# A change to a kernel

A Trainium2 kernel in raw Bass. Each change is traced through the code before it is run; then its result is given, and at the end why.

## The inputs

From the reference program:

~~~python
kernel_name = 'mk_early_fusion_d1_tok_img768_r4_b605f3'
~~~

The reference program's inputs, by name, type and shape:

~~~text
x: float32 [32, 3, 96, 96]
txt: float32 [32, 128, 192]
L0_tok_ln_gamma: float32 [3840]
L0_tok_ln_beta: float32 [3840]
L0_tok_W: float32 [192, 3840]
L0_tok_b: float32 [192]
L0_attn_w_key: float32 [512, 192]
L0_attn_w_value: float32 [512, 192]
L0_attn_w_query: float32 [512, 192]
L0_attn_w_gate: float32 [8, 192]
L0_attn_w_out: float32 [192, 512]
L0_ffn_norm_w: float32 [192]
L0_ffn_router_w: float32 [8, 192]
L0_ffn_gate_w: float32 [8, 384, 192]
L0_ffn_up_w: float32 [8, 384, 192]
L0_ffn_down_w: float32 [8, 192, 384]
~~~

## The kernel

This version passes the check below. Parts that the changes do not touch are left out, as marked.

~~~python
import itertools
from contextlib import ExitStack
import concourse.bass as bass
from concourse import mybir
ALU = mybir.AluOpType
ACT = mybir.ActivationFunctionType
AX = mybir.AxisListType
F32 = mybir.dt.float32
F32R = mybir.dt.float32r
BF16 = mybir.dt.bfloat16
I32 = mybir.dt.int32
U32 = mybir.dt.uint32
P = 128
B = 32
D = 192
DH = 96
GRID = 6
NPATCH = GRID * GRID
CH = 3
PARTS = 5
PFEAT = 16 * 16 * PARTS * CH
SEQ = 164
TQ = 4
TILES = SEQ // TQ
PTILES = NPATCH // TQ
CHUNK = 16
HEAD_S = 3 * CHUNK
CT_TILES = CHUNK // TQ
CHUNKS = -(-SEQ // CHUNK)
NH = 8
DK = 64
SPAD = CHUNKS * CHUNK
NE = 8
DE = 384
FC = DE // P
REGION = TILES * P + P
SLOTS = TILES * 2 + NE - 1
TAB = SLOTS + 2
D1 = P
D2 = D - P
LN_EPS = 1e-5
RMS_EPS = 1e-6
DECAY = 0.95
WRITE = 0.1
C_KEY, C_TOK = 0, CHUNKS
C_MASK = C_TOK + TILES
C_STAT = C_MASK + CHUNK
C_EXP = C_STAT + 24
C_SLOT = C_EXP + NE
C_DEST = C_SLOT + TAB
C_PAD = C_DEST + TILES
C_EPS = C_PAD + 2
C_SEL = C_EPS + 2
C_PICK = C_SEL + TQ
C_ONE = C_PICK + CHUNK
C_ALL = C_ONE + 2
WCOLS = 30
Q_GATE, Q_NORM, Q_GB = 0, 2 * P, 2 * P + 2
Q_ALL = Q_GB + 2 * WCOLS
EARLY = (0, 1, 2, 5, 6)
LATE = (3, 4, 7, 8)
DROW = D + 3
TOKENS = B * SEQ
GROUP = 4
LOADS = (0, 1, 2, 4, 8, 12, 16, 20, 24, 28, 32, 36, 40, 41)
XC = D + NE
AC = XC + NE
DOWN_UNITS = 4
UNITS = DOWN_UNITS + 3 * NE
RING = 3
PATCH_BANK = (0, 1, 5, 6)
PROJ_BANK = (4, 7, 2, 3)
LN_GROUPS = (range(9, 17), range(17, 25), range(25, 33), range(33, 41), EARLY, LATE)
NORMED = tuple(t for g in LN_GROUPS for t in g)
XBUF = 3
TURNS = 2 * CHUNKS
class Steps:
    def __init__(self, eng, sem):
        self.eng, self.sem, self.base, self.n = eng, sem, 0, 0
    def mark(self, ins):
        self.n += 1
        return ins.then_inc(self.sem, 1)
    def wait(self):
        self.eng.wait_ge(self.sem, self.base + self.n)
    def wait_apart(self):
        self.wait()
        self.eng.nop(nofuse=True)
    def link(self, ins):
        self.mark(ins)
        self.wait()
def build(nc, pixels, bands, text, W, bias, attn_w, par, norm_w, router_w, gu_w, down_w, consts, out):
    with ExitStack() as ctx:
        ctx.enter_context(nc.allow_non_contiguous_dma("small transposed parameters"))
        base0 = nc.sbuf_base + (-nc.sbuf_base) % 64
        top = [base0]
        def at(name, shape, dt, offset):
            return nc.alloc_sbuf_tensor_at(name, shape, dt, offset=offset)
        def room(nbytes):
            a = top[0]
            top[0] = a + nbytes + (-nbytes) % 32
            assert top[0] <= nc.sbuf_usable_end, top[0]
            return a
        def sb(name, shape, dt=F32):
            n = 4 if dt != BF16 else 2
            for s in shape[1:]:
                n *= s
            return at(name, shape, dt, room(n))
        def sem(name):
            return ctx.enter_context(nc.semaphore(name))
        r_w = room(NE * 3 * 2 * DE * 4 + NE * FC * 2 * D * 4)
        r_hres = room(TILES * D * 4)
        r_kv = room(2 * 2 * CHUNKS * P * 4)
        r_gh = room(2 * 2 * NH * D * 4)
        imgT = at("imgT", [P, 8, 4, CH, P], F32, r_w)
        band = [at(f"band{i}", [P, CH, 16, 64], F32, r_w + 49152 + 12288 * i) for i in range(2)]
        wraw = at("wraw", [P, WCOLS, D], F32, r_gh)
        aw = at("aw", [P, 3584], F32, r_gh)
        wkT = aw[0:DH, 0:1024].rearrange("p (m f) -> p m f", m=2)
        wvT = aw[0:DH, 1024:2048].rearrange("p (m f) -> p m f", m=2)
        wq = aw[:, 2048:2816].rearrange("p (c d) -> p c d", d=D)
        woT = aw[:, 2816:3584].rearrange("p (c d) -> p c d", d=D)
        x0 = at("x0", [P, D], F32, r_gh + 14336)
        x0n = at("x0n", [P, D], F32, r_gh + 15104)
        x0T = at("x0T", [DH, 2, SPAD], F32, r_gh + 15872)
        sqjunk = at("sqjunk", [P, CH, 16, 32], BF16, r_gh + 17280 + 1536)
        k0T, v0T = (at(n, [P, 4, SPAD], F32, r_gh + 17280 + 2816 * i) for i, n in enumerate(("k0T", "v0T")))
        r_wd = r_w + NE * 3 * 2 * DE * 4
        wa = at("wa", [P, NE * 3 * 2 * DE], F32R, r_w)
        wa5 = wa[:].rearrange("p (e r w f) -> p e r w f", e=NE, r=3, w=2)
        wd = at("wd", [P, NE * FC * 2 * D], F32R, r_wd)
        wd4 = wd[:].rearrange("p (g h d) -> p g h d", h=2, d=D)
        ring = [at(f"ring{i}", [P, DE], F32, r_gh + 18688 + 1536 * i) for i in range(RING)]
        wcT = at("wcT", [P, 24, 193], F32, r_kv)
        rw8 = at("rw8", [NE, D], F32, r_kv + 18560)
        nw8 = at("nw8", [NE, D], F32, r_kv + 19328)
        biasr = at("biasr", [1, D], F32, r_kv + 20096)
        rowsb = at("rowsb", [2, 2, D], F32, r_kv + 20864)
        keysT = at("keysT", [DH, 2, CHUNKS, P], F32, r_kv)
        valsT = at("valsT", [DH, 2, CHUNKS, P], F32, r_kv + 2 * CHUNKS * P * 4)
        hres = at("hres", [P, TILES * D], F32, r_hres)
        sm = at("sm", [P, 512], F32, r_gh + 4096)
        arow = [at(f"arow{i}", [P, D], F32, r_gh + 6144 + 768 * i) for i in range(2)]
        crow = [at(f"crow{i}", [P, XC], F32, r_gh + 7680 + 800 * i) for i in range(2)]
        xfd = [at(f"xf{p}", [P, CT_TILES, DROW], F32, r_gh + 9280 + 3136 * p) for p in range(XBUF)]
        r_ffn = r_kv
        xh = [at(f"xh{i}", [P, 2 * P], F32R, r_ffn + 1024 * i) for i in range(2)]
        xl = [at(f"xl{i}", [P, 2 * P], F32R, r_ffn + 2048 + 1024 * i) for i in range(2)]
        sg = [at(f"sg{i}", [P, DE], F32, r_ffn + 4096 + 1536 * i) for i in range(2)]
        hh = [at(f"hh{i}", [P, DE], F32, r_ffn + 7168 + 1536 * i) for i in range(2)]
        hth = [at(f"hth{i}", [P, DE], F32R, r_ffn + 10240 + 1536 * i) for i in range(2)]
        htl = [at(f"htl{i}", [P, DE], F32R, r_ffn + 13312 + 1536 * i) for i in range(2)]
        ysb = [at(f"ysb{i}", [P, D], F32, r_ffn + 16384 + 768 * i) for i in range(2)]
        ylo = [at(f"ylo{i}", [P, D], F32, r_ffn + 17920 + 768 * i) for i in range(2)]
        yall = at("yall", [P, TILES * 2 * D], F32, r_w)
        r_fix = top[0]
        top[0] = r_gh
        tab = sb("tab", [P, 2, TAB], I32)
        slotf = sb("slotf", [P, 3, TAB])
        tabf = sb("tabf", [P, TAB, NE])
        ct = sb("ct", [P, 8, NE])
        cti = sb("cti", [P, 2, NE], I32)
        wts = sb("wts", [P, TILES * 2])
        esum = sb("esum", [P, TILES])
        dest = sb("dest", [P, SLOTS], U32)
        assert top[0] <= r_gh + 6144
        top[0] = r_fix
        cst = sb("cst", [P, C_ALL])
        ident = sb("ident", [P, P])
        ltri = sb("ltri", [P, P], BF16)
        onesb = sb("onesb", [P, P], BF16)
        scb = sb("scb", [P, 2, D])
        sumwb, constb = scb[:, 0, :], scb[:, 1, :]
        onesf = sb("onesf", [P, P])
        qpar = sb("qpar", [P, Q_ALL])
        wgR = qpar[0:DH, Q_GATE:Q_NORM].rearrange("p (m f) -> p m f", m=2)
        nwab = qpar[:, Q_NORM:Q_GB]
        gb = qpar[:, Q_GB:Q_ALL].rearrange("p (c k) -> p c k", k=2)
        selr = sb("selr", [P, 2, PTILES + 3, TQ])
        wqm = sb("wqm", [P, 4])
        rwm = sb("rwm", [NE, 1])
        rwsc = sb("rwsc", [DH, 2, NE])
# ... lines 182 to 204 left out
        r_xT0 = room(4096)
        xT = [at("xT0", [DH, 2, 512], F32, r_xT0), at("xT1", [DH, 2, 512], F32, r_gh)]
        tmp = [at(f"tmp{i}", [P, D], F32, r_xT0 + 2048 + 768 * i) for i in range(2)]
        zrow = sb("zrow", [P, DROW])
# ... lines 209 to 216 left out
        disp = nc.dram_tensor("disp", [(NE + 1) * REGION, DROW], F32, kind="Internal").ap()
        ydram = nc.dram_tensor("ydram", [2 * TOKENS + 4 * P, D], F32, kind="Internal").ap()
        bank = [ctx.enter_context(nc.psum_tensor(f"bank{i}", [P, 512], F32)) for i in range(5)]
        pair = ctx.enter_context(nc.psum_tensor("pair", [P, 1024], F32))
        bank += [pair[:, 0:512], pair[:, 512:1024]]
        bank.append(ctx.enter_context(nc.psum_tensor("bank7", [P, 512], F32)))
        pair4 = pair[:].rearrange("p (k w) -> p k w", k=2)[:, :, 0:2 * AC].rearrange("p k (j w) -> p k j w", j=2)
        RK = 2 * AC
# ... lines 225 to 229 left out
        s_rawd, s_rawm = sem("raw_down_in"), [sem(f"raw_main_in{e}") for e in range(NE)]
        s_rawr = [sem(f"raw_rest_in{i}") for i in range(RING)]
        s_pool = sem("pool_steps")
        s_dve, s_act = sem("dve_steps"), sem("act_steps")
# ... lines 234 to 236 left out
        s_router = sem("router_centred")
        s_sq = sem("squares")
        s_pat, s_patout, s_pv, s_psd = sem("patch_mm"), sem("patch_read"), sem("patch_var"), sem("patch_std")
        s_ptok = sem("patch_tokens")
        s_v0, s_sd0, s_x0n, s_x0t, s_x0T = (sem(n) for n in ("var0", "std0", "x0_norm", "x0T_mm", "x0T_out"))
        s_wqc, s_rw8, s_h1, s_zpad = sem("queries_centred"), sem("router_in"), sem("text_normed"), sem("pads_zeroed")
        s_rsel, s_pick, s_head = sem("selection_ready"), sem("selection_mm"), sem("selection_out")
        s_k0, s_k0out, s_k0head, s_v0head = (sem(n) for n in ("projection_mm", "projection_out", "key_head_out", "value_head_out"))
        s_kv, s_kvout, s_vvout, s_g8, s_g8out, s_gs, s_kgr = (sem(n) for n in (
            "kv_mm", "keys_out", "vals_out", "gate_mm", "gate_out", "gate_picked", "gate_ready"))
        s_v1, s_sd1, s_r1 = sem("var1"), sem("std1"), sem("rstd1")
        s_t, s_xT = sem("xT_mm"), sem("xT_out")
        s_sc, s_sm = sem("scores_mm"), sem("scores_masked")
        s_rt, s_rows = sem("rows_mm"), sem("rows_out")
        s_o, s_h2, s_z, s_nu, s_ns, s_st0 = (sem(n) for n in (
            "attn_mm", "h2_ready", "router_sums", "state_mm", "state_ready", "state_zeroed"))
        s_v2, s_sd2, s_s2, s_xf = sem("var2"), sem("std2"), sem("rstd2"), sem("xf_ready")
        s_e, s_pf, s_pos, s_upd = (sem(n) for n in ("onehots", "prefix_mm", "positions", "residual_ready"))
        s_scat = [[sem(f"scattered{p}_{j}") for j in range(4)] for p in range(XBUF)]
        s_hi, s_lo, s_cnt = sem("expert_high"), sem("expert_low"), sem("counts_ready")
        s_cread, s_tab, s_zf = sem("counts_mm"), sem("table"), sem("tail_zeroed")
        s_xs = [sem(f"xs_in{i}") for i in range(2)]
        s_ys = [sem(f"y_stored{i}") for i in range(2)]
        s_xst, s_xh, s_xlo, s_gu, s_sg, s_hh = (sem(n) for n in (
            "xsT_mm", "xsT_high", "xsT_low", "gate_up_mm", "silu", "hidden"))
        s_ht, s_hth, s_htl, s_dn, s_y = (sem(n) for n in (
            "hiddenT_mm", "hiddenT_high", "hiddenT_low", "down_mm", "y_ready"))
        s_ylo = sem("down_low_out")
        s_exp, s_w, s_dest, s_dnow = (sem(n) for n in (
            "softmax_exp", "weights_ready", "result_rows", "result_rows_copied"))
        s_yg = [sem(f"results_in{i}") for i in range(len(LOADS) - 1)]
        s_fin, s_out = sem("final_ready"), [sem("out_stored_sp"), sem("out_stored_act")]
        y_rows = ydram[0:2 * TOKENS, :].rearrange("(p n k) d -> p n (k d)", n=TILES, k=2)
        out_q = out.rearrange("b (n q) d -> q b n d", q=TQ)
        hres3 = hres.rearrange("p (n d) -> p n d", d=D)
        block = ctx.enter_context(nc.Block())
        def seat(h):
            return NH // 2 * (h % 2) + h // 2
        def wcol(dr):
            return 6 * (dr + 1) + (0, 0, 3, 6)[dr + 1]
        def pipeline(eng, step, parts, ahead, peel=0):
            first, last = -max(ahead), SLOTS - 1 - min(ahead)
            lo = -min(ahead) + (-min(ahead)) % 2 + peel
            n = (SLOTS - max(ahead) - lo) // 2
            def there(k):
                return "".join(p for p, a in zip(parts, ahead) if 0 <= k + a < SLOTS)
            for k in range(first, lo):
                step(k, k % 2, there(k))
            with eng.Fori(0, n) as i:
                for b in range(2):
                    step(2 * i + (lo + b), b)
            for k in range(lo + 2 * n, last + 1):
                step(k, k % 2, there(k))
        def of_group(row, g):
            if g < 4:
                return row[:, LN_GROUPS[g][0]:LN_GROUPS[g][-1] + 1]
            if g == 4:
                return row[:, 0:7]
            names = "p (a b) q -> p a b q" if len(row.shape) == 3 else "p (a b) -> p a b"
            return row[:, 3:11].rearrange(names, b=4)[:, :, 0:2]
        def nt(c):
            return min(CT_TILES, TILES - CT_TILES * c)
        def scattered(c):
            return 32 * (c // XBUF)
        def unit(n):
            k = n - DOWN_UNITS
            return None if k < 0 else (k // 3, k % 3)
        def turn_units(t):
            return range(t * UNITS // TURNS, (t + 1) * UNITS // TURNS)
        def load_results(eng, g):
            t, n = LOADS[g], LOADS[g + 1] - LOADS[g]
            eng.dma_start(yall[:, 2 * D * t:2 * D * (t + n)].rearrange("p (n w) -> p n w", n=n),
                          y_rows[:, t:t + n, :]).then_inc(s_yg[g], 16)
        def store_results(eng, side):
            for t in range(0, TILES, GROUP):
                n = min(GROUP, TILES - t)
                eng.wait_ge(s_fin, t + n)
                for q in (2 * side, 2 * side + 1):
                    eng.dma_start(out_q[q][:, t:t + n, :], hres3[32 * q:32 * q + 32, t:t + n, :]).then_inc(s_out[side], 16)
        head_bank = (bank[0][:, 0:4 * HEAD_S], bank[2][:, P:P + 4 * HEAD_S])
        @block.sync
        def _(sp):
# ... lines 319 to 338 left out
            for e in range(NE):
                sp.dma_start(wa5[:, e, 1].bitcast(F32), gu_w[0:P, e]).then_inc(s_rawm[e], 16)
            sp.wait_ge(s_kv, 4 * NH)
            for r in range(2 * NE):
                if r >= RING:
                    sp.wait_ge(s_lo, DOWN_UNITS + 3 * ((r - RING) // 2) + (r - RING) % 2 + 2)
                for half in range(2):
                    sp.dma_start(ring[r % RING][64 * half:64 * half + 64, :], gu_w[P:D, r // 2, r % 2]).then_inc(s_rawr[r % RING], 16)
            sp.dma_start(disp[NE * REGION:NE * REGION + P, :], zrow[:]).then_inc(s_zf, 16)
            sp.wait_ge(s_cnt, 1)
            for e in range(NE):
                n = sp.value_load(cti[0:1, 1, e:e + 1], min_val=0, max_val=TILES * P)
                sp.dma_start(disp[bass.ds(n + e * REGION, P), :], zrow[:]).then_inc(s_zf, 16)
            sp.wait_ge(s_zf, 16 * (NE + 1))
            sp.wait_ge(s_tab, 1)
            for p in range(XBUF):
                for j in range(4):
                    n = len([c for c in range(p, CHUNKS, XBUF) if 4 * c + j < TILES])
                    sp.wait_ge(s_scat[p][j], 32 * n)
            def load_slot(s, b, first=False):
                if not first:
                    sp.wait_ge(s_xst, s - 1)
                    sp.wait_ge(s_dest, s - 1)
                row = sp.value_load(tab[0:1, 0, bass.ds(s, 1)], min_val=0, max_val=NE * REGION)
                sp.dma_start(xs[b][:, 0:D], disp[bass.ds(row, P), 0:D]).then_inc(s_xs[b], 16)
                sp.dma_start(xs[b][:, D:2 * P + 3], disp[bass.ds(row, P), D1:DROW]).then_inc(s_xs[b], 16)
            load_slot(0, 0, True)
            load_slot(1, 1, True)
            with sp.Fori(0, SLOTS // 2 - 1) as i:
                for b in range(2):
                    load_slot(2 * i + 2 + b, b)
            if SLOTS % 2:
                load_slot(SLOTS - 1, 0)
            for b in range(2):
                sp.wait_ge(s_ys[b], 16 * ((SLOTS + 1 - b) // 2))
            for g in range(0, len(LOADS) - 1, 2):
                load_results(sp, g)
# ... lines 376 to 379 left out
        def _(act):
# ... lines 381 to 387 left out
            def square(out, src, k):
                nc.scalar.activation(out, src, ACT.Square, accum_out=sc[:, k // 12, k % 12:k % 12 + 1]).then_inc(s_sq, 1)
                act.wait_ge(s_sq, next(square_n))
            def squares(p):
                i, j = p // 3, p % 3
                lines = (0, 1) if i == 0 else (i + 1,)
                if j == 0:
                    for b in lines:
                        act.wait_ge(s_band[b], 16)
                for b in lines:
                    square(sqjunk[:], band[b % 2][:, :, :, 16 * j:16 * j + 32], 12 * j + 3 * b + 1)
                square(sqjunk[:, :, 0:8, 0:16], band[i % 2][:, :, 8:16, 16 * j + 8:16 * j + 24], 12 * j + 3 * i + 2)
                square(sqjunk[:, :, 0:8, 0:16], band[(i + 1) % 2][:, :, 0:8, 16 * j + 8:16 * j + 24], 12 * j + 3 * i + 3)
            def projection(n):
                act.wait_ge(s_k0, n + 1)
                to = (k0T, v0T)[n // 2]
                nc.scalar.copy(to[:, 2 * (n % 2):2 * (n % 2) + 2, HEAD_S:SPAD],
                               bank[PROJ_BANK[n]][:, 0:2 * (SPAD - HEAD_S)].rearrange("p (k s) -> p k s", k=2)).then_inc(s_k0out, 1)
# ... lines 406 to 408 left out
            def std_text(g):
                act.wait_ge(s_v1, g + 1)
                nc.scalar.activation(of_group(std1, g), of_group(mvt[:, :, 1], g), ACT.Sqrt,
                                     bias=cst[:, C_EPS:C_EPS + 1]).then_inc(s_sd1, 1)
            def add_norm(g):
                act.wait_ge(s_r1, g + 1)
                for t in LN_GROUPS[g]:
                    nc.scalar.activation(hres3[:, t, :], hres3[:, t, :], ACT.Identity, scale=a1[:, t:t + 1],
                                         bias=b1[:, t:t + 1]).then_inc(s_h1, 1)
# ... lines 418 to 433 left out
            def keys(h):
                act.wait_ge(s_kv, h + 1)
                nc.scalar.copy(keysT[:, :, 3:CHUNKS, CHUNK * seat(h):CHUNK * seat(h) + CHUNK],
                               bank[4 + h % 4][0:DH, 0:2 * (SPAD - HEAD_S)].rearrange("p (m c s) -> p m c s", m=2, s=CHUNK)
                               ).then_inc(s_kvout, 1)
# ... lines 439 to 450 left out
            nc.scalar.preload_act_table_set("sqrt_and_others")
            def xT_out(c, half):
                act.wait_ge(s_t, 2 * c + half + 1)
                if c >= 2:
                    act.wait_ge(s_nu, c - 1)
                w = P * min(2, nt(c) - 2 * half)
                nc.scalar.copy(xT[c % 2][:, :, 256 * half:256 * half + w],
                               bank[1][0:DH, :].rearrange("p (m s) -> p m s", m=2)[:, :, 0:w]).then_inc(s_xT, 1)
# ... lines 459 to 464 left out
            def rows(c):
                act.wait_ge(s_rt, c + 1)
                if c >= 2:
                    act.wait_ge(s_nu, c - 1)
                nc.scalar.activation(crow[c % 2][:], bank[7][:, D:D + XC], ACT.Copy,
                                     scale=kgate[:, c:c + 1]).then_inc(s_rows, 1)
                nc.scalar.copy(arow[c % 2][:], bank[7][:, 0:D]).then_inc(s_rows, 1)
            def state_out(c):
                act.wait_ge(s_nu, c)
                nc.scalar.copy(nst[c % 2][:, :, 0:XC], bank[4][0:DH, 0:2 * XC].rearrange("p (m d) -> p m d", m=2)
                               ).then_inc(s_ns, 1)
            def std2(c):
                act.wait_ge(s_v2, c + 1)
                v = mv2[:, 0:nt(c), 1]
                nc.scalar.activation(sq[:, 0, 0:nt(c)], v, ACT.Sqrt, bias=cst[:, C_EPS:C_EPS + 1])
                nc.scalar.activation(sq[:, 1, 0:nt(c)], v, ACT.Sqrt, scale=1.0 + RMS_EPS,
                                     bias=cst[:, C_EPS + 1:C_EPS + 2]).then_inc(s_sd2, 1)
            def norm2(c):
                act.wait_ge(s_s2, c + 1)
                n, x = nt(c), c % XBUF
                if c >= XBUF:
                    for j in range(n):
                        act.wait_ge(s_scat[x][j], scattered(c))
                nc.scalar.copy(xfd[x][:, 0:n, D + 1:DROW],
                               cst[:, C_DEST + 4 * c:C_DEST + 4 * c + n].unsqueeze(2).to_broadcast([P, n, 2]))
                nc.scalar.copy(xfd[x][:, 0:n, D], idxf[:, 8 * c:8 * c + 2 * n].rearrange("p (j k) -> p j k", k=2)[:, :, 0])
                for j in range(n):
                    nc.scalar.activation(xfd[c % XBUF][:, j, 0:D], hres3[:, 4 * c + j, :], ACT.Identity,
                                         scale=rs[:, c, 1, j:j + 1], bias=bb[:, c, 1, j:j + 1]).then_inc(s_xf, 1)
            def add_norm2(c):
                for j in range(nt(c)):
                    t = hres3[:, 4 * c + j, :]
                    nc.scalar.activation(t, t, ACT.Identity, scale=a2[:, c, j:j + 1],
                                         bias=bb[:, c, 0, j:j + 1]).then_inc(s_upd, 1)
            def high(n):
                if unit(n) is None:
# ... lines 501 to 503 left out
                    ins = nc.scalar.copy(wd4[:, g, 0, :], wd4[:, g, 1, :].bitcast(F32))
                else:
                    e, k = unit(n)
                    if k == 0:
                        act.wait_ge(s_rawm[e], 16)
                        ins = nc.scalar.activation(wa5[:, e, 0], wa5[:, e, 1].bitcast(F32), ACT.Copy, scale=nwab[:, 0:1])
                    else:
                        r = 2 * e + k - 1
                        act.wait_ge(s_rawr[r % RING], 32 * (r // RING + 1))
                        ins = nc.scalar.activation(wa5[:, e, 2, k - 1], ring[r % RING][:], ACT.Copy, scale=nwab[:, 1:2])
                ins.then_inc(s_hi, 1)
            act.wait_ge(s_kgr, 1)
# ... lines 516 to 542 left out
            def step(k, b, parts="xsht"):
# ... lines 544 to 546 left out
                if "s" in parts:
                    act.wait_ge(s_gu, k + 2)
                    nc.scalar.activation(sg[1 - b][:], bank[2 * (1 - b)][:, 0:DE], ACT.Silu).then_inc(s_sg, 1)
                if "h" in parts:
                    act.wait_ge(s_ht, k + 1)
                    nc.scalar.copy(hth[b][:], bank[4][:, 0:DE]).then_inc(s_hth, 1)
                if "t" in parts:
                    o = 1 - b
                    act.wait_ge(s_dn, k)
                    if not isinstance(k, int) or k > 2:
                        act.wait_ge(s_y, k - 2)
                    nc.scalar.copy(ylo[o][:], bank[6 + o][:, D:2 * D]).then_inc(s_ylo, 1)
            pipeline(act, step, "xsht", (2, 1, 0, -1), peel=2)
            for b in range(2):
                act.wait_ge(s_ys[b], 16 * ((SLOTS + 1 - b) // 2))
            for g in range(1, len(LOADS) - 1, 2):
                load_results(act, g)
            store_results(act, 1)
        @block.gpsimd
        def _(pool):
            pool.memset(onesf[:], 1.0).then_inc(s_pool, 1)
            pool.memset(ident[:], 0.0).then_inc(s_pool, 1)
            pool.memset(onesb[:], 1.0).then_inc(s_pool, 1)
            pool.memset(ltri[:], 1.0).then_inc(s_pool, 1)
            pool.wait_ge(s_pool, 4)
            pool.affine_select(out=ident[:], in_=ident[:], compare_op=ALU.not_equal, fill=1.0, base=0,
                               pattern=[[-1, P]], channel_multiplier=1)
            pool.affine_select(out=ltri[:], in_=ltri[:], compare_op=ALU.is_gt, fill=0.0, base=0,
                               pattern=[[1, P]], channel_multiplier=-1).then_inc(s_cons, 1)
            def scatter(c):
                pool.wait_ge(s_pos, c + 1)
                for j in range(nt(c)):
                    pool.wait_ge(s_xf, 4 * c + j + 1)
                    pool.nop(nofuse=True)
                    for k in range(2):
                        pool.indirect_dma_start(disp, bass.IndirectOffsetOnAxis(
                            ap=posu[c % XBUF][:, 2 * j + k:2 * j + k + 1], axis=0), xfd[c % XBUF][:, j, :], None
                            ).then_inc(s_scat[c % XBUF][j], 16)
            for c in range(CHUNKS):
                scatter(c)
            def store(k, b):
                pool.wait_ge(s_y, k + 1)
                pool.tensor_copy(dnow[b][:], dest[:, bass.ds(k, 1)]).then_inc(s_dnow, 1)
                pool.wait_ge(s_dnow, k + 1)
                pool.nop(nofuse=True)
                pool.indirect_dma_start(ydram, bass.IndirectOffsetOnAxis(ap=dnow[b][:], axis=0),
                                        ysb[b][:], None).then_inc(s_ys[b], 16)
            with pool.Fori(0, SLOTS // 2) as i:
                for b in range(2):
                    store(2 * i + b, b)
            if SLOTS % 2:
                store(SLOTS - 1, 0)
        @block.tensor
        def _(pe):
            pe.wait_ge(s_par, 16)
            for k in range(WCOLS):
                if k % 15 == 0:
                    pe.wait_ge(s_wraw[k // 15], 16)
                pe.matmul(bank[4][0:2, 0:D], gb[:, k, :], wraw[:, k, :], start=(k == 0), stop=False)
            pe.wait_ge(s_cst, 16)
            pe.wait_ge(s_bias, 16)
            pe.matmul(bank[4][0:2, 0:D], cst[0:1, C_ONE:C_ONE + 2], biasr[:], start=False, stop=True).then_inc(s_row, 1)
            def patch(p):
                i, j = p // 3, p % 3
                if p == 0:
                    pe.wait_ge(s_wprep, 1)
                    pe.wait_ge(s_img[0], 16)
                if j == 0:
                    pe.wait_ge(s_img[i + 1], 16)
                if p >= 4:
                    pe.wait_ge(s_patout, p - 3)
                for k in range(24):
                    dr, s, c = k // 6, k // 3 % 2, k % 3
                    ins = pe.matmul(bank[PATCH_BANK[p % 4]][:, 0:193], imgT[:, 2 * i + dr, j + s, c, :], wcT[:, k, :],
                                    start=(k == 0), stop=(k == 23))
                ins.then_inc(s_pat, 1)
            patch(0)
            pe.wait_ge(s_rowm, 1)
            pe.matmul(bank[4][:, 0:2 * D], onesf[0:2, :], rowsb[:].rearrange("p k d -> p (k d)"), start=True, stop=True
                      ).then_inc(s_spread, 1)
            pe.wait_ge(s_cons, 1)
# ... lines 628 to 631 left out
            def project(dst, w, hp, a, b):
                for m in range(2):
                    ins = pe.matmul(dst, w[:, m, P * hp:P * hp + P], x0T[:, m, a:b], start=(m == 0), stop=(m == 1))
                return ins
            def values_of(h, m, which):
                o = 64 * (h % 2)
                return ((wq, k0T), (woT, v0T))[which][0][o:o + 64, h // 2, DH * m:DH * m + DH]
            def text_kv(which, hp):
                w = SPAD - HEAD_S
                if hp >= 2:
                    pe.wait_ge((s_kvout, s_vvout)[which], 2 * hp - 2)
                elif which:
                    pe.wait_ge(s_kvout, 2 * hp + 6)
                for m in range(2):
                    for o in range(2):
                        ins = pe.matmul(bank[4 + 2 * (hp % 2) + o][0:DH, w * m:w * m + w], values_of(2 * hp + o, m, which),
                                        (k0T, v0T)[which][64 * o:64 * o + 64, hp, HEAD_S:SPAD], start=True, stop=True)
                        if m:
                            ins.then_inc(s_kv, 1)
            def head_kv(which, hp):
                for m in range(2):
                    for o in range(2):
                        ins = pe.matmul(bank[4 + 2 * which + o][0:DH, 192 * m:192 * m + 192].rearrange(
                                            "p (c f) -> p c f", c=3)[:, :, CHUNK * hp:CHUNK * hp + CHUNK],
                                        values_of(2 * hp + o, m, which), (k0T, v0T)[which][64 * o:64 * o + 64, hp, 0:HEAD_S],
                                        start=True, stop=True)
                        if m:
                            ins.then_inc(s_kv, 1)
            def turn(c, half):
                tiles = range(4 * c + 2 * half, 4 * c + min(nt(c), 2 * half + 2))
                pe.wait_ge(s_h1, 1 + max(NORMED.index(t) for t in tiles))
                if c or half:
                    pe.wait_ge(s_xT, 2 * c + half)
                for jj, t in enumerate(tiles):
                    for m in range(2):
                        ins = pe.transpose(bank[1][0:DH, 256 * m + P * jj:256 * m + P * jj + P],
                                           hres3[:, t, DH * m:DH * m + DH], ident[:])
                ins.then_inc(s_t, 1)
# ... lines 670 to 690 left out
            def pick(tiles):
                a, n = tiles[0], len(tiles)
                pe.matmul(x0sel[:, :, a:a + n, :], onesf[:, 0:DH], selr[:, 1, a:a + n].unsqueeze(1).to_broadcast([P, 2, n, TQ]),
                          start=True, stop=False)
                for t in tiles:
                    for m in range(2):
                        ins = pe.matmul(x0sel[:, m, t, :], hres3[:, t, DH * m:DH * m + DH], selr[:, 0, t, :],
                                        start=False, stop=(t == tiles[-1] and m == 1))
                return ins
            pe.wait_ge(s_rsel, 1)
# ... lines 701 to 707 left out
            pe.wait_ge(s_patout, 9)
            for which in range(2):
                for hp in range(4):
                    ins = project(head_bank[which][:, HEAD_S * hp:HEAD_S * hp + HEAD_S], (wkT, wvT)[which], hp, 0, HEAD_S)
                ins.then_inc(s_k0, 1)
            text_kv(1, 1)
# ... lines 714 to 718 left out
            text_kv(1, 3)
            for which in range(2):
                pe.wait_ge((s_k0head, s_v0head)[which], 1)
                pe.wait_ge(s_vvout, 6 + 2 * which)
                for hp in range(4):
                    head_kv(which, hp)
            def rows(c):
                if c:
                    pe.wait_ge(s_rows, 2 * c)
                for k in range(4):
                    pe.transpose(bank[7][:, DH * k:DH * k + DH], (keysT, valsT)[k // 2][:, k % 2, c, :], ident[0:DH, 0:DH])
                for m in range(2):
                    ins = pe.matmul(bank[7][:, 2 * D:2 * D + NE], valsT[:, m, c, :], rwsc[:, m, :],
                                    start=(m == 0), stop=(m == 1))
                ins.then_inc(s_rt, 1)
            def scores(c):
                w = P * nt(c)
                pe.wait_ge(s_xT, 2 * c + (nt(c) + 1) // 2)
                if c:
                    pe.wait_ge(s_sm, c)
                for m in range(2):
                    ins = pe.matmul(bank[0][:, 0:w], keysT[:, m, c, :], xT[c % 2][:, m, 0:w], start=(m == 0), stop=(m == 1))
                ins.then_inc(s_sc, 1)
            def past(c, j):
                o = bank[5 + j // 2][:, AC * (j % 2):AC * (j % 2) + AC]
                for m in range(2):
                    pe.matmul(o, xT[c % 2][:, m, P * j:P * j + P], nst[c % 2][:, m, :], start=(m == 0), stop=False)
            def present(c, j):
                o = bank[5 + j // 2][:, AC * (j % 2):AC * (j % 2) + XC]
                return pe.matmul(o, sm[:, P * j:P * j + P], crow[c % 2][:], start=False, stop=True)
            def ranks(c):
                pe.wait_ge(s_e, c + 1)
                o = bank[6][:, RK:RK + NE * nt(c)]
                pe.matmul(o, ltri[:], eb[:, :, 1:1 + nt(c)], start=True, stop=False)
                pe.matmul(o, onesb[:], ecs[:, :, 0:nt(c)], start=False, stop=True).then_inc(s_pf, 1)
            def state(c):
                pe.wait_ge(s_ns, c + 1)
                for m in range(2):
                    ins = pe.matmul(bank[4][0:DH, XC * m:XC * m + XC], arow[c % 2][:, DH * m:DH * m + DH], crow[c % 2][:],
                                    start=False, stop=True, skip_group_check=True)
                ins.then_inc(s_nu, 1)
            turn(0, 1)
# ... lines 761 to 796 left out
                    rows(c + 2)
                if c + 1 < CHUNKS:
                    scores(c + 1)
            pe.wait_ge(s_pos, CHUNKS - 1)
            ranks(CHUNKS - 1)
            pe.wait_ge(s_pos, CHUNKS)
            pe.matmul(bank[6][:, RK + 64:RK + 64 + NE], onesb[:], ecs[:, :, nt(CHUNKS - 1)], start=True, stop=True
                      ).then_inc(s_cread, 1)
            pe.wait_ge(s_lo, UNITS)
            pe.wait_ge(s_tab, 1)
            gate_reg = [pe.alloc_register(f"gate_expert{b}") for b in range(2)]
            down_reg = [pe.alloc_register(f"down_expert{b}") for b in range(2)]
            for b in range(2):
                pe.reg_load(gate_reg[b], tab[0:1, 1, b:b + 1])
                pe.reg_load(down_reg[b], tab[0:1, 1, b:b + 1])
            def step(k, b, parts="xght"):
                if "x" in parts:
                    pe.wait_ge(s_xs[b], 16 * (k - b + 4))
                    if not isinstance(k, int) or k >= -1:
                        pe.wait_ge(s_xlo, k + 2)
                    for m in range(2):
                        ins = pe.transpose(bank[5][:, P * m:P * m + P], xs[b][:, P * m:P * m + P], ident[:])
                    ins.then_inc(s_xst, 1)
                if "g" in parts:
                    o = 1 - b
                    e = pe.snap(gate_reg[o], min_val=0, max_val=NE - 1)
                    pe.wait_ge(s_xlo, k + 2)
                    for which in range(2):
                        high, low, rest = (wa[:, bass.ds(e * (6 * DE) + 2 * DE * r + DE * which, DE)] for r in range(3))
                        acc = bank[2 * o + which][:, 0:DE]
                        pe.matmul(acc, xh[o][:, 0:P], high, start=True, stop=False)
                        pe.matmul(acc, xh[o][:, 0:P], low, start=False, stop=False)
                        pe.matmul(acc, xl[o][:, 0:P], high, start=False, stop=False)
                        pe.matmul(acc, xh[o][:, P:2 * P], rest, start=False, stop=False)
                        ins = pe.matmul(acc, xl[o][:, P:2 * P], rest, start=False, stop=True)
                    ins.then_inc(s_gu, 1)
                if "h" in parts:
                    pe.wait_ge(s_hh, k + 1)
                    if not isinstance(k, int) or k >= 1:
                        pe.wait_ge(s_htl, k)
                    for c in range(FC):
                        ins = pe.transpose(bank[4][:, P * c:P * c + P], hh[b][:, P * c:P * c + P], ident[:])
                    ins.then_inc(s_ht, 1)
                if "t" in parts:
                    o = 1 - b
                    e = pe.snap(down_reg[o], min_val=0, max_val=NE - 1)
                    pe.wait_ge(s_htl, k)
                    for c in range(FC):
                        both = bass.ds(e * (FC * 2 * D) + c * 2 * D, 2 * D)
                        high = bass.ds(e * (FC * 2 * D) + c * 2 * D, D)
                        pe.matmul(bank[6 + o][:, 0:2 * D], hth[o][:, P * c:P * c + P], wd[:, both],
                                  start=(c == 0), stop=False)
                        ins = pe.matmul(bank[6 + o][:, 0:D], htl[o][:, P * c:P * c + P], wd[:, high],
                                        start=False, stop=(c == FC - 1))
                    ins.then_inc(s_dn, 1)
                if "g" in parts:
                    pe.reg_mov(down_reg[1 - b], gate_reg[1 - b])
                    if not isinstance(k, int) or k + 3 < TAB:
                        pe.reg_load(gate_reg[1 - b], tab[0:1, 1, bass.ds(k + 3, 1)])
            pipeline(pe, step, "xght", (2, 1, 0, -1))
        @block.vector
        def _(v):
# ... lines 859 to 909 left out
            def patch_out(p):
                i, j = p // 3, p % 3
                acc = bank[PATCH_BANK[p % 4]]
                v.wait_ge(s_sq, 4 * min(p + 1, 3) + 3 * max(0, p - 2))
                st.link(v.tensor_reduce(var, sc[:, j, 3 * i + 1:3 * i + 5], AX.X, ALU.add))
                st.link(v.tensor_scalar(var, var, 1.0 / PFEAT, LN_EPS, ALU.mult, ALU.add))
                v.wait_ge(s_pat, p + 1)
                st.link(v.tensor_scalar(mean, acc[:, D:D + 1], -1.0 / PFEAT, None, ALU.mult))
                st.link(v.tensor_tensor(q, mean, mean, ALU.mult))
                v.tensor_tensor(sd2[:, 16 + p:17 + p], var, q, ALU.subtract).then_inc(s_pv, 1)
                t = tmp[p % 2]
                v.scalar_tensor_tensor(out=t[:], in0=sumwb, scalar=mean, in1=acc[:, 0:D],
                                       op0=ALU.mult, op1=ALU.add).then_inc(s_patout, 1)
            def patch_norm(p):
# ... lines 924 to 935 left out
            def bn1(tiles, at):
                for t in tiles:
                    st.mark(v.bn_stats(stats[:, t - at, :], hres3[:, t, :]))
                st.wait_apart()
                for t in tiles:
                    ins = v.bn_aggr(mvt[:, t, :], stats[:, t - at, :])
                return ins
            def stats1(g):
                if g == 0:
                    v.wait_ge(s_txt, 16)
                bn1(LN_GROUPS[g], LN_GROUPS[g][0]).then_inc(s_v1, 1)
            def scale1(g):
# ... lines 948 to 953 left out
                if g < 4:
                    st.mark(ins)
                else:
                    st.link(ins)
                    shape = [P, 7, TQ] if g == 4 else [P, 2, 2, TQ]
# ... lines 959 to 1014 left out
            def vals(h):
                v.wait_ge(s_kv, NH + h + 1)
                v.tensor_copy(valsT[:, :, 3:CHUNKS, CHUNK * seat(h):CHUNK * seat(h) + CHUNK],
                              bank[4 + h % 4][0:DH, 0:2 * (SPAD - HEAD_S)].rearrange("p (m c s) -> p m c s", m=2, s=CHUNK)
                              ).then_inc(s_vvout, 1)
# ... lines 1020 to 1042 left out
            def mask(c):
                w = P * nt(c)
                v.wait_ge(s_sc, c + 1)
                v.tensor_tensor(sm[:, 0:w].rearrange("p (t b) -> p t b", b=B),
                                bank[0][:, 0:w].rearrange("p (t b) -> p t b", b=B),
                                cst[:, C_MASK:C_MASK + TQ * nt(c)].unsqueeze(2).to_broadcast([P, TQ * nt(c), B]),
                                ALU.mult).then_inc(s_sm, 1)
            def residual(c):
                for j in range(nt(c)):
                    n = 4 * c + j
                    if j % 2 == 0:
                        v.wait_ge(s_o, 2 * c + j // 2 + 1)
                    v.scalar_tensor_tensor(out=hres3[:, n, :], in0=pair4[:, j // 2, j % 2, 0:D], scalar=aD[:, n:n + 1],
                                           in1=hres3[:, n, :], op0=ALU.mult, op1=ALU.add).then_inc(s_h2, 1)
            def sums(c):
                a, b = -(-nt(c) // 2), min(2, nt(c))
                zz = z[:, 0:nt(c), :].rearrange("p (k j) e -> p k j e", k=a)
                st.link(v.tensor_tensor(zz, pair4[:, 0:a, 0:b, D:XC],
                                        aD[:, 4 * c:4 * c + nt(c)].rearrange("p (k j) -> p k j", k=a).unsqueeze(3)
                                        .to_broadcast([P, a, b, NE]), ALU.mult))
                v.tensor_tensor(zz, pair4[:, 0:a, 0:b, XC:AC], zz, ALU.add).then_inc(s_z, 1)
            def stats_2(c):
                v.wait_ge(s_h2, 4 * c + nt(c))
                for j in range(nt(c)):
                    st.mark(v.bn_stats(stats2[:, j, :], hres3[:, 4 * c + j, :]))
                st.wait_apart()
                for j in range(nt(c)):
                    ins = v.bn_aggr(mv2[:, j, :], stats2[:, j, :])
                ins.then_inc(s_v2, 1)
            def picks(c):
                n = nt(c)
                v.wait_ge(s_z, c + 1)
                if c:
                    st.mark(v.tensor_copy(eb[:, :, 0], ecs[:, :, 4]))
                v.nop(nofuse=True)
                t8 = top8[:, 32 * c:32 * c + 8 * n].rearrange("p (j e) -> p j e", e=8)
                for j in range(n):
# ... lines 1080 to 1103 left out
                                        .to_broadcast([P, n, 2, NE]), ALU.mult))
                st.link(v.tensor_reduce(rk, ohm[:, 0:16 * n].rearrange("p (a e) -> p a e", e=NE), AX.X, ALU.add))
                if c >= XBUF:
                    for j in range(n):
                        v.wait_ge(s_scat[x][j], scattered(c))
                v.scalar_tensor_tensor(out=posu[x][:, 0:2 * n], in0=fi, scalar=float(REGION), in1=rk,
                                       op0=ALU.mult, op1=ALU.add).then_inc(s_pos, 1)
            def scale2(c):
                n = nt(c)
                v.wait_ge(s_sd2, c + 1)
                st.link(v.reciprocal(rs[:, c, :, 0:n], sq[:, :, 0:n]))
                st.mark(v.tensor_scalar(a2[:, c, 0:n], rs[:, c, 0, 0:n], 1.0, None, ALU.add))
                v.scalar_tensor_tensor(out=bb[:, c, :, 0:n], in0=mv2[:, 0:n, 0].unsqueeze(1).to_broadcast([P, 2, n]),
                                       scalar=-1.0, in1=rs[:, c, :, 0:n], op0=ALU.mult, op1=ALU.mult).then_inc(s_s2, 1)
                v.wait_ge(s_s2, c + 1)
            def low(n):
                v.wait_ge(s_hi, n + 1)
                if unit(n) is None:
                    raw = wd4[:, 6 * n:6 * n + 6, 1, :]
                    ins = v.tensor_tensor(raw, raw.bitcast(F32), wd4[:, 6 * n:6 * n + 6, 0, :].bitcast(F32), ALU.subtract)
                else:
                    e, k = unit(n)
                    if k == 0:
                        raw = wa5[:, e, 1]
                        ins = v.scalar_tensor_tensor(out=raw, in0=raw.bitcast(F32), scalar=nwab[:, 0:1],
                                                     in1=wa5[:, e, 0].bitcast(F32), op0=ALU.mult, op1=ALU.subtract)
                    else:
                        both = wa5[64:P, e, 2, k - 1, :]
                        ins = v.scalar_tensor_tensor(out=both, in0=ring[(2 * e + k - 1) % RING][64:P, :], scalar=nwab[64:P, 1:2],
                                                     in1=both.bitcast(F32), op0=ALU.mult, op1=ALU.subtract)
                ins.then_inc(s_lo, 1)
            mask(0)
            for c in range(CHUNKS):
                for n in turn_units(2 * c):
                    low(n)
                residual(c)
                sums(c)
                picks(c)
                stats_2(c)
                if c + 1 < CHUNKS:
                    mask(c + 1)
                places(c)
                for n in turn_units(2 * c + 1):
                    low(n)
                scale2(c)
            v.wait_ge(s_cread, 1)
            cnt, til, cum, fst, one = (ct[:, k, :] for k in range(5))
            st.mark(v.memset(one, 1.0))
            st.mark(v.tensor_scalar(cnt, bank[6][:, RK + 64:RK + 64 + NE], float(P - 1), None, ALU.add))
            v.tensor_copy(cti[:, 1, :], bank[6][:, RK + 64:RK + 64 + NE]).then_inc(s_cnt, 1)
            st.wait()
            st.link(v.tensor_copy(cti[:, 0, :], cnt))
            st.link(v.tensor_scalar(cti[:, 0, :], cti[:, 0, :], 7, None, ALU.arith_shift_right))
            st.link(v.tensor_copy(til, cti[:, 0, :]))
            st.link(v.tensor_tensor_scan(cum, one, til, 0.0, ALU.mult, ALU.add))
            st.link(v.tensor_tensor(fst, cum, til, ALU.subtract))
# ... lines 1160 to 1170 left out
            st.link(v.tensor_scalar(slotf[:, 0, :], slotf[:, 0, :], float(NE - 1), None, ALU.min))
            st.mark(v.tensor_copy(tab[:, 0, :], slotf[:, 1, :]))
            v.tensor_copy(tab[:, 1, :], slotf[:, 0, :]).then_inc(s_tab, 1)
            st.wait()
            t4 = top8[:].rearrange("p (c j e) -> p c j e", j=4, e=8)
# ... lines 1176 to 1184 left out
            def step(k, b, parts="xght"):
                if "x" in parts:
                    v.wait_ge(s_xst, k + 3)
                    v.scalar_tensor_tensor(out=dest[:, bass.ds(k + 2, 1)], in0=xs[b][:, 2 * P:2 * P + 1],
                                           scalar=slotf[:, 0, bass.ds(k + 2, 1)],
                                           in1=xs[b][:, 2 * P + 1 + b:2 * P + 2 + b],
                                           op0=ALU.not_equal, op1=ALU.add).then_inc(s_dest, 1)
                    v.wait_ge(s_xh, k + 3)
                    v.tensor_tensor(xl[b][:], bank[5][:, 0:2 * P], xh[b][:].bitcast(F32), ALU.subtract).then_inc(s_xlo, 1)
                if "g" in parts:
                    o = 1 - b
                    v.wait_ge(s_sg, k + 2)
                    v.tensor_tensor(hh[o][:], sg[o][:], bank[2 * o + 1][:, 0:DE], ALU.mult).then_inc(s_hh, 1)
                if "h" in parts:
                    v.wait_ge(s_hth, k + 1)
                    v.tensor_tensor(htl[b][:], bank[4][:, 0:DE], hth[b][:].bitcast(F32), ALU.subtract).then_inc(s_htl, 1)
                if "t" in parts:
                    o = 1 - b
                    v.wait_ge(s_ylo, k)
                    if not isinstance(k, int) or k > 2:
                        v.wait_ge(s_ys[o], 8 * (k - 1 - o))
                    v.tensor_tensor(ysb[o][:], bank[6 + o][:, 0:D], ylo[o][:], ALU.add).then_inc(s_y, 1)
            pipeline(v, step, "xght", (2, 1, 0, -1), peel=2)
            v.wait_ge(s_upd, TILES)
            for n in range(TILES):
                if n % 2 == 0:
# ... lines 1211 to 1214 left out
                    for k in range(2):
                        for a in pair:
# ... lines 1217 to 1219 left out
                            if k:
                                ins.then_inc(s_fin, 1)
                            else:
                                st.mark(ins)
                        st.wait()
_INS = ['x', 'txt', 'L0_tok_ln_gamma', 'L0_tok_ln_beta', 'L0_tok_W', 'L0_tok_b', 'L0_attn_w_key', 'L0_attn_w_value',
        'L0_attn_w_query', 'L0_attn_w_gate', 'L0_attn_w_out', 'L0_ffn_norm_w', 'L0_ffn_router_w', 'L0_ffn_gate_w',
        'L0_ffn_up_w', 'L0_ffn_down_w']
def shape_constants():
    import numpy as np
    c = np.zeros((P, C_ALL), np.float64)
    p = np.arange(P)
# ... lines 1232 to 1238 left out
    for k in range(24):
        dr, s = k // 6 - 1, k // 3 % 2
        inner = (right if s == 0 else ~right) if dr in (0, 1) else np.zeros(P, bool)
        c[:, C_STAT + k] = 1.0 + inner
    c[:, C_EXP:C_EXP + NE] = np.arange(NE)
# ... lines 1244 to 1253 left out
def lay_out(inputs):
    import numpy as np
    x, txt = inputs["x"], inputs["txt"]
    quads = np.zeros((TQ, B, CH, 64, 64), np.float32)
# ... lines 1258 to 1284 left out
    small[:, Q_NORM + 1] = np.tile(inputs["L0_ffn_norm_w"][P:], 2)
# ... lines 1286 to 1301 left out
def kernel(**inputs):
# ... lines 1303 to 1308 left out
    for name in laid:
        a = np.ascontiguousarray(laid[name])
        arrays[f"in_{name}"] = a
        args.append(nc.dram_tensor(f"in_{name}", a.shape, mybir.dt.from_np(a.dtype), kind="ExternalInput").ap())
    args.append(nc.dram_tensor("out_0", (B, SEQ, D), F32, kind="ExternalOutput").ap())
# ... lines 1314 to 1317 left out
~~~

## The check

Each version is built for the chip and then run in the instruction-level simulator with its race detector on. The run must end, and the outputs must be finite and agree with the reference within bounds. A version can fail by a data race, a semaphore race, a deadlock, NaN or inf, wrong values, a read of memory that it has not written, or a refusal by the build. The simulator fills memory that was never written with NaN and refuses most reads of bytes that still belong to an earlier tile. The race detector takes semaphore waits and drains, with what follows from them, as order. Queue order serves between TensorE's matmuls and transposes, except in the row-tile case below; on another engine it does not order a compute instruction's write after an earlier compute instruction's read, whatever the distance. It also counts as data races, when nothing orders them, two engines on one PSUM bank and 32-partition quadrant, reads included; two matmuls from different row tiles of one tiling mode into one bank and quadrant; and two Pool instructions in which different Q7 cores both read or both write the same 16 partitions, the cores being counted from each operand's start partition. A wait on an engine's compute instruction covers its earlier compute instructions. Most reads of SBUF or PSUM bytes last written under another tensor's name are refused, padding included.

## Change 1, to the kernel above

~~~diff
--- before.py
+++ after.py
@@ -73,6 +73,7 @@
 LN_GROUPS = (range(9, 17), range(17, 25), range(25, 33), range(33, 41), EARLY, LATE)
 NORMED = tuple(t for g in LN_GROUPS for t in g)
 XBUF = 3
+AHEAD = 4
 TURNS = 2 * CHUNKS
 class Steps:
     def __init__(self, eng, sem):
@@ -151,6 +152,7 @@
         htl = [at(f"htl{i}", [P, DE], F32R, r_ffn + 13312 + 1536 * i) for i in range(2)]
         ysb = [at(f"ysb{i}", [P, D], F32, r_ffn + 16384 + 768 * i) for i in range(2)]
         ylo = [at(f"ylo{i}", [P, D], F32, r_ffn + 17920 + 768 * i) for i in range(2)]
+        upr = [at(f"upr{i}", [P, DE], F32R, r_gh + 6144 + 1536 * i) for i in range(2)]
         yall = at("yall", [P, TILES * 2 * D], F32, r_w)
         r_fix = top[0]
         top[0] = r_gh
@@ -261,7 +263,7 @@
             "xsT_mm", "xsT_high", "xsT_low", "gate_up_mm", "silu", "hidden"))
         s_ht, s_hth, s_htl, s_dn, s_y = (sem(n) for n in (
             "hiddenT_mm", "hiddenT_high", "hiddenT_low", "down_mm", "y_ready"))
-        s_ylo = sem("down_low_out")
+        s_ylo, s_upr = sem("down_low_out"), sem("up_rest_fetched")
         s_exp, s_w, s_dest, s_dnow = (sem(n) for n in (
             "softmax_exp", "weights_ready", "result_rows", "result_rows_copied"))
         s_yg = [sem(f"results_in{i}") for i in range(len(LOADS) - 1)]
@@ -591,11 +593,24 @@
                 pool.nop(nofuse=True)
                 pool.indirect_dma_start(ydram, bass.IndirectOffsetOnAxis(ap=dnow[b][:], axis=0),
                                         ysb[b][:], None).then_inc(s_ys[b], 16)
-            with pool.Fori(0, SLOTS // 2) as i:
+            def fetch(s, b):
+                if not isinstance(s, int) or s >= 2:
+                    pool.wait_ge(s_gu, s - 1)
+                e = pool.value_load(tab[0:1, 1, bass.ds(s, 1)], min_val=0, max_val=NE - 1)
+                pool.tensor_copy(upr[b][64:P, :], wa[64:P, bass.ds(e * (6 * DE) + 5 * DE, DE)]).then_inc(s_upr, 1)
+            pool.wait_ge(s_lo, UNITS)
+            pool.wait_ge(s_tab, 1)
+            for s in range(AHEAD):
+                fetch(s, s % 2)
+            n = (SLOTS - AHEAD) // 2
+            with pool.Fori(0, n) as i:
                 for b in range(2):
+                    fetch(2 * i + (AHEAD + b), b)
                     store(2 * i + b, b)
-            if SLOTS % 2:
-                store(SLOTS - 1, 0)
+            for k in range(2 * n, SLOTS):
+                if k + AHEAD < SLOTS:
+                    fetch(k + AHEAD, k % 2)
+                store(k, k % 2)
         @block.tensor
         def _(pe):
             pe.wait_ge(s_par, 16)
@@ -821,6 +836,7 @@
                     o = 1 - b
                     e = pe.snap(gate_reg[o], min_val=0, max_val=NE - 1)
                     pe.wait_ge(s_xlo, k + 2)
+                    pe.wait_ge(s_upr, k + 2)
                     for which in range(2):
                         high, low, rest = (wa[:, bass.ds(e * (6 * DE) + 2 * DE * r + DE * which, DE)] for r in range(3))
                         acc = bank[2 * o + which][:, 0:DE]
@@ -828,7 +844,10 @@
                         pe.matmul(acc, xh[o][:, 0:P], low, start=False, stop=False)
                         pe.matmul(acc, xl[o][:, 0:P], high, start=False, stop=False)
                         pe.matmul(acc, xh[o][:, P:2 * P], rest, start=False, stop=False)
-                        ins = pe.matmul(acc, xl[o][:, P:2 * P], rest, start=False, stop=True)
+                    for which in range(2):
+                        a = 64 * which
+                        rest = upr[o][a:a + 64, :] if which else wa[0:64, bass.ds(e * (6 * DE) + 4 * DE, DE)]
+                        ins = pe.matmul(bank[2 * o + which][:, 0:DE], xl[o][a:a + 64, P:2 * P], rest, start=False, stop=True)
                     ins.then_inc(s_gu, 1)
                 if "h" in parts:
                     pe.wait_ge(s_hh, k + 1)
@@ -1128,8 +1147,9 @@
                         ins = v.scalar_tensor_tensor(out=raw, in0=raw.bitcast(F32), scalar=nwab[:, 0:1],
                                                      in1=wa5[:, e, 0].bitcast(F32), op0=ALU.mult, op1=ALU.subtract)
                     else:
-                        both = wa5[64:P, e, 2, k - 1, :]
-                        ins = v.scalar_tensor_tensor(out=both, in0=ring[(2 * e + k - 1) % RING][64:P, :], scalar=nwab[64:P, 1:2],
+                        half = slice(64, P) if k == 1 else slice(0, 64)
+                        both = wa5[half, e, 2, k - 1, :]
+                        ins = v.scalar_tensor_tensor(out=both, in0=ring[(2 * e + k - 1) % RING][half, :], scalar=nwab[half, 1:2],
                                                      in1=both.bitcast(F32), op0=ALU.mult, op1=ALU.subtract)
                 ins.then_inc(s_lo, 1)
             mask(0)
~~~

### Trace

1. Hunks in order.
 - `AHEAD = 4`: new constant.
 - `upr`: two F32R [128, 384] tensors at r_gh+6144 and r_gh+7680, so bytes 6144 to 9216 of that region.
 - `s_upr`: a new semaphore.
 - Pool: a new `fetch`, two waits, four fetches ahead, a loop of `fetch` then `store`, and a new tail.
 - PE, gate/up: a wait on `s_upr`; the last matmul of each group becomes a K=64 one, gate from partition 0 of `wa`, up from partition 64 of `upr`.
 - DVE `low`: for k == 2 the low part goes to partitions 0:64 instead of 64:128.

2. Values. `load_slot` fills `xs` columns 128:192 with features 128..191, and columns 192:256 with the same features again. After the transpose, both 64-row halves of `xl[o][:, P:2*P]` therefore hold the same low parts. The ring is loaded into both partition halves with the same weights. `high` writes the rounded product on all 128 partitions, then `low` replaces one half by the remainder. For gate, rows 0:64 are high and rows 64:128 low. For up it is now the reverse. The matmul of `xh` by `rest` still sums high and low. The changed matmul takes xl by high only: gate reads `wa` at 4*DE (r=2, w=0) rows 0:64, and up reads the copy of 5*DE (r=2, w=1) rows 64:128. Only low times low is dropped, which is second order. The values hold.

3. `low` operands for k == 2: `ring`, `nwab` and `both` all start at partition 0, one quadrant, so the Vector quadrant question does not arise. Column Q_NORM+1 is tiled twice, so rows 0:64 carry the right scale. The increment of `s_lo` is unchanged, so the ring release on SP is too.

4. Row tiles. Gate goes from rows 0:64 into bank 2o, up from rows 64:128 into bank 2o+1. Could they share a bank? No: the two 64-row matmuls write different banks. The other matmuls there have K=128, another tiling mode, and `text_kv` shows the same pattern of 64-row halves into separate banks. The group's `stop=True` comes last in each bank, and `start=True` was on its first matmul. `s_gu` sits on the up matmul, the last one issued; TensorE matmuls complete in program order.

5. Bytes of `upr`. They lie over `arow` (6144 to 7680) and part of `crow` (7680 to 9280). `xfd` begins at 9280, and the `tab` group is asserted to end by 6144. Pool first writes after `s_tab`. DVE sets that after `s_cread`, which PE increments after its last present and state matmuls, so the readers are covered. ACT writes `arow` in `rows`; DVE waits on the last chunk's `s_sd2` before `s_cread`, and ACT's earlier work is covered by that if `rows` precedes it (the calling order there is left out). The place of `xs` and `dnow` is also left out. PE reads only `upr[64:128]`, the part that `fetch` writes.

6. Reuse of `upr[b]`. `fetch(s)` waits `s_gu >= s-1`, so slots 0..s-2 are finished, and s-2 is the last reader of that buffer. PE at step k handles slot k+1 and waits `s_upr >= k+2`, that is, fetches 0..k+1. At k=-1 it asks 1, at k=0 it asks 2, at k=87 it asks 89. SLOTS = 89, n = 42: the loop fetches 4..87 and stores 0..83; the tail fetches 88 at k=84 and stores 84..88. The counts agree.

7. Can Pool and PE block each other? `fetch(4)` precedes `store(0)` and needs slot 2's gate/up, at PE step 1. That step needs `s_xlo >= 3` and `s_upr >= 3`, both available before any store. For a middle k, `fetch(k+4)` needs slot k+2, at PE step k+1, with `s_xlo >= k+3` from DVE step k. Before that, DVE step k-1 waits for the store of slot k-4, already issued. At the tail `fetch(88)` needs `s_gu >= 87`, slot 86, with stores to 83 issued. There is no cycle.

8. Reads of `wa`. `s_lo >= UNITS` covers all 28 units, and each `low(n)` waited on `s_hi`, so the rows that only ACT wrote are covered too. `yall` overwrites `wa` only after all `s_ys`; the store of slot 88 follows y, gate/up and `s_upr` 89. That chain closes it.

9. Neighbours on Pool. The new copy is `pool.tensor_copy(upr[b][64:P, :], wa[64:P, ...])`; directly behind it on the queue `store` issues `pool.tensor_copy(dnow[b][:], dest[:, bass.ds(k, 1)])`. The bytes differ, but which Q7 cores serve them? The check counts cores from each operand's start partition. The fetch starts at 64 with 64 partitions, so cores 0 to 3 serve 64..127. The store starts at 0, so cores 4 to 7 serve 64..127. Both instructions read and both write partitions 64..79, by core 0 in one and core 4 in the other, and so on up to 127. The check counts that pair as a data race unless something orders them.

10. Is there such an order? The only wait between them is `pool.wait_ge(s_y, k + 1)`. First trip: `fetch(4)`, the fifth increment of `s_upr`, then `s_y >= 1`. Slot 0's result comes from the down matmul at PE step 1, before which PE has waited only `s_upr >= 3`. `s_upr >= 5` is first asked at step 3, for slot 4. So `s_y >= 1` does not imply that `fetch(4)` is done. Middle trip k=40: `fetch(44)` makes `s_upr` 45, and slot 40's result follows a wait of 43 at step 41. At the tail, `fetch(88)` makes 89, while slot 84 follows a wait of 87. The gap is two in each case.

11. Does Pool's own queue help? The GPSIMD page of the Trainium skill says consecutive Pool instructions are no barrier between Q7 cores: each starts the next instruction when its own share is done, and a wait on the producer's semaphore is needed. Pool has no wait on `s_upr`. The `nop` and the `s_dnow` wait come after the second copy. In the other direction, `store(k)` to `fetch(k+5)`, the wait `s_dnow >= k+1` closes it; the four leading fetches share one core mapping.

12. Remaining places: register-addressed `wa` on Pool has a like form on PE, and `tab` is read behind `s_tab`. Reading F32R on Pool without a bitcast is not settled by a printed line, but output and input have one dtype.

13. Weighing: arithmetic, slot counts, buffer reuse and progress hold. The fault that stands is the unordered pair of Pool copies with different start partitions, present on every trip from `fetch(4)` and `store(0)` on, whatever the timing. The forecast is a data race report between the fetch into `upr` and the copy into `dnow`. The residual doubt is whether the detector asks for shared bytes as well as shared partitions; as the check is worded, partitions suffice.

Verdict before the run: it fails with a data race (chance of passing: 20 in 100).

### Result

The version failed with a data race.

~~~text
RaceCondition: Serialization hazard (Pool instruction with Q7 core 4 reading SBUF partitions 64-79 then Pool instruction with Q7 core 0 reading SBUF partitions 64-79): the earlier instruction completes at semaphore $190 >= 128 and engine Pool has only waited for $190 >= 96 when the current instruction issues; two Q7 cores both reading, or both writing, the same 16 SBUF partitions at the same time can corrupt data and hang the Pool engine (seen on trn2 hardware). Make the Pool engine wait for the earlier instruction's completion before it issues the current one.
Earlier instruction:
I-1551 :  PL DMACopy out=[dt.float32@disp_set:[[195, 48384], [1, 195]]] in=[dt.float32@xf0_78_set:[[780, 128], [1, 195]], dt.uint32@posu0_152_set+1:[[8, 128], [1, 1]], R[Pool_last_index_1549]] queue=qPoolDynamic mode=Copy oob_is_err=True cce_op=AluOpType.bypass single_packet=False ant_dge_precooked=False  update:S[scattered0_0]+=16
Current instruction:
I-1596 :  PL TensorCopy out=[dt.float32r@upr0_97_set+24576:[[384, 64], [1, 384]]] in=[dt.float32r@wa_60_set:R[Pool_tmp_1603][[18432, 64], [1, 384]]]  update:S[up_rest_fetched]++1
~~~

## Trying a fix

Steps 9 and 10 found the core mismatch but named another pair. Here the earlier instruction is a scatter DMA, whose offsets `posu0` start at partition 0, so core 4 reads 64-79. The `fetch` copy starts at 64, so core 0 reads them. `scattered0_0` gains 32 per chunk from chunks 0, 3, 6, 9: 128. Pool inherits only 96, through `s_xf` behind `norm2(9)`, and then issues the first `fetch`. The change's `upr[b][64:P, :]` and `wa[64:P, ...]` set it off. The same slip meets the `dnow` copy, and each `store` DMA, which reads `dnow` and completes only at `s_ys`. Pool can be held by a wait for each of these or by an explicit drain, or all can count cores from partition 0. The second cures every pair and keeps the DMAs overlapping.

~~~diff
--- before.py
+++ after.py
@@ -598,5 +598,5 @@
                     pool.wait_ge(s_gu, s - 1)
                 e = pool.value_load(tab[0:1, 1, bass.ds(s, 1)], min_val=0, max_val=NE - 1)
-                pool.tensor_copy(upr[b][64:P, :], wa[64:P, bass.ds(e * (6 * DE) + 5 * DE, DE)]).then_inc(s_upr, 1)
+                pool.tensor_copy(upr[b][:], wa[:, bass.ds(e * (6 * DE) + 5 * DE, DE)]).then_inc(s_upr, 1)
             pool.wait_ge(s_lo, UNITS)
             pool.wait_ge(s_tab, 1)
~~~

With all 128 partitions copied, core 4 serves 64-79 in the fetch, in the scatter and in both parts of `store`, so no pair has two cores on the same 16 partitions. Rows 0:64 of `wa` are final behind `s_lo`, and the extra rows of `upr` lie over bytes whose readers are already covered. Semaphore counts and space stay the same. The remaining risk is a fault hidden until now in the left-out placements of `xs` and `dnow`, or in the row-tiled matmuls. Chance of passing: 80 in 100.

The patched version passed the check.

The run confirms that one shared core mapping satisfies the check; the patched version was not run on a chip. The patch cures the fault and keeps the overlap, at the price of copying 64 rows that nothing reads. Waits on Pool for `s_scat`, `s_upr` and `s_ys` are another place to mend. That `norm2(9)` carried the count rests on its left-out call; the printed wait before `s_pos` gives the same. The try's "each `store` DMA" is too wide: only the stores of slots 0 to 83 have a `fetch` behind them, and the last five have none.

## Why change 1 failed

The deciding rule is the message's, with the count from the start partition stated by the check. Before the change the printed scatters and stores all started at partition 0, which kept each core on its own partitions. SP's waits for the full scatter counts did not order `fetch(0)` and `fetch(1)`, which wait for nothing behind them. From `fetch(2)` on, the wait for `s_gu` follows those waits through the loads into `xs`.

A chip can be harmed: the message cites trn2 hardware, and step 11 gives the skill's rule. How often it would strike here is not run.

The trace in hindsight. The mechanism was right, the reported pair wrong. Steps 9 and 11 decided it.

Step 11 is false where "the wait `s_dnow >= k+1` closes it": that covers only the `dnow` copy, not the store's later `indirect_dma_start`. It also overlooked the scatters, the last of which nothing orders before `fetch(0)` and `fetch(1)`.

Step 13 dates the fault too late with "from `fetch(4)` and `store(0)` on", which holds only for the pair of step 9, and its forecast "between the fetch into `upr` and the copy into `dnow`" is not what the report named.

The pair in steps 9 and 10 was never reported by a run; in the patched version both of its copies start at partition 0. Recounting steps 6, 7 and 10 agrees. Step 5 rested partly on left-out lines; the passing run raised no objection to the `upr` placement.

To carry over. When a Pool instruction has an operand at a start partition other than that of other Pool instructions, compare its core map with every one, before or after it, that may be in flight with it, indirect DMAs included. Where different cores both read or both write the same 16 partitions, check that Pool issues the later one behind a wait that follows the earlier one's completion, directly or through other engines, or behind an explicit drain of Pool.
